# A change to a kernel

A Trainium2 kernel in raw Bass. Each change is traced through the code before it is run; then its result is given, and at the end why.

## The inputs

From the reference program:

~~~python
kernel_name = 'mk_gnn_ffn_d1_gnn_r64_30b0cf'
~~~

The reference program's inputs, by name, type and shape:

~~~text
x: float32 [20000, 512]
src: int32 [10000]
dst: int32 [10000]
L0_gnn_Wl0: float32 [512, 512]
L0_gnn_bl0: float32 [512]
L0_gnn_Wr0: float32 [512, 512]
L0_gnn_br0: float32 [512]
L0_gnn_att0: float32 [4, 128]
L0_gnn_bias0: float32 [512]
L0_gnn_Wl1: float32 [512, 512]
L0_gnn_bl1: float32 [512]
L0_gnn_Wr1: float32 [512, 512]
L0_gnn_br1: float32 [512]
L0_gnn_att1: float32 [4, 128]
L0_gnn_bias1: float32 [512]
L0_ffn_gfc1_w: float32 [512, 512]
L0_ffn_gfc1_b: float32 [512]
L0_ffn_gfc2_w: float32 [8, 512]
L0_ffn_gfc2_b: float32 [8]
L0_ffn_W1: float32 [32, 512]
L0_ffn_b1: float32 [32]
L0_ffn_W2: float32 [512, 32]
L0_ffn_b2: float32 [512]
L0_ffn_ln_g: float32 [512]
L0_ffn_ln_b: float32 [512]
L0_ffn_tv_W1: float32 [8, 32, 512]
L0_ffn_tv_b1: float32 [8, 32]
L0_ffn_tv_W2: float32 [8, 512, 32]
L0_ffn_tv_b2: float32 [8, 512]
L0_ffn_tv_ln_g: float32 [8, 512]
L0_ffn_tv_ln_b: float32 [8, 512]
~~~

## The kernel

This version passes the check below. Parts that the changes do not touch are left out, as marked.

~~~python
import numpy as np
from contextlib import ExitStack
import concourse.bass as bass
from concourse import mybir
F32 = mybir.dt.float32
F32R = mybir.dt.float32r
BF16 = mybir.dt.bfloat16
I32 = mybir.dt.int32
U32 = mybir.dt.uint32
ALU = mybir.AluOpType
ACT = mybir.ActivationFunctionType
AX = mybir.AxisListType
P = 128
U = 6
LEAD = U
D = 512
H = 4
C = D // H
# ... lines 19 to 24 stand in the diff
MERGE = 0.03
BIG = 1e30
SKIP = 32768.0
class Tile:
    def __init__(self, i, u, rows):
        self.i, self.u, self.rows = i, u, rows
        self.t = i * U + u
        self.t_b = u % 2
    def ready(self):
        return self.t + (LEAD + 1)
    def before(self, n):
        return self.t + (LEAD + 1 - n)
def run_tiles(eng, n_rows, steps, peel=0):
    full, rest = divmod(n_rows, P)
    n = full + (rest > 0)
    most = max(a for _, a in steps)
    loops = (full - most - peel) // U
    def static(t):
        return Tile(t // U, t % U, P if t < full else rest)
    for k in range(most):
        for step, ahead in steps:
            if k >= most - ahead:
                step(static(k - (most - ahead)))
    for t in range(peel):
        for step, ahead in steps:
            step(static(t + ahead))
    with eng.Fori(0, loops) as i:
        for u in range(U):
            for step, ahead in steps:
                step(Tile(i + (u + peel + ahead) // U, (u + peel + ahead) % U, P))
    for t in range(peel + loops * U, n):
        for step, ahead in steps:
            if t + ahead < n:
                step(static(t + ahead))
def build(nc, x, src, dst, w, out):
    N, E = x.shape[0], src.shape[0]
    n_tiles = -(-N // P)
# ... lines 62 to 64 left out
    def sb(name, shape, dt=F32):
        return ctx.enter_context(nc.sbuf_tensor(name, shape, dt))
    xl_table = nc.dram_tensor("xl_table", [N, D], F32, kind="Internal")
    xr_table = nc.dram_tensor("xr_table", [N, D], F32, kind="Internal")
    state = nc.dram_tensor("state", [N, SW], F32, kind="Internal")
    x1_table = nc.dram_tensor("x1_table", [N, D], F32, kind="Internal")
    with ctx:
# ... lines 72 to 75 left out
        earlier = sb("earlier", [P, P])
        ones = sb("ones", [P, 1])
        head_rows = sb("head_rows", [H, H, P])
        eps = sb("eps", [P, 1])
        unit_bias = sb("unit_bias", [33, D], F32R)
        bias_ones = sb("bias_ones", [33, P], F32R)
        src_i = sb("src_i", [P, e_tiles], I32)
        dst_i = sb("dst_i", [P, e_tiles], I32)
# ... lines 84 to 93 stand in the diff
        xin = sb("xin", [P, U, D])
        sin = sb("sin", [P, U, SW])
        xlS = sb("xlS", [P, U, SW])
        xrS = sb("xrS", [P, U, D])
        nrm = sb("nrm", [P, 2, D])
        hiT = sb("hiT", [P, 2, KC, P], F32R)
        loT = sb("loT", [P, 2, KC, P], F32R)
# ... lines 101 to 105 left out
        st6 = sb("st6", [P, 2, 6])
        mv = sb("mv", [P, 2, 2])
        rs4 = sb("rs4", [P, 2, H])
        banks = [ctx.enter_context(nc.psum_tensor(f"bank{i}", [P, D], F32)) for i in range(8)]
        rows_gathered = [ctx.enter_context(nc.semaphore(f"rows_gathered{u}")) for u in range(U)]
        state_gathered = [ctx.enter_context(nc.semaphore(f"state_gathered{b}")) for b in range(2)]
        state_scattered = ctx.enter_context(nc.semaphore("state_scattered"))
        g = dict(N=N, E=E, n_tiles=n_tiles, e_full=e_full, e_rest=e_rest, e_tiles=e_tiles, w=w,
# ... lines 114 to 120 stand in the diff
        constants(nc, src, dst, w, g)
        for layer in range(2):
            transform(nc, layer, x, g)
            edge_pass(nc, layer, g)
        gate(nc, x, g)
        merge(nc, w, g)
        ffn(nc, out, g)
# ... lines 128 to 133 left out
def phase_semaphores(nc, c, name, products, slots=()):
    s = {p: c.enter_context(nc.semaphore(f"{name}_{p}")) for p in products.split()}
    for p in slots:
        s[p] = [c.enter_context(nc.semaphore(f"{name}_{p}{u}")) for u in range(U)]
    c.callback(lambda: clear(nc, [q for v in s.values() for q in (v if type(v) is list else [v])]))
    return s
# ... lines 140 to 148 left out
def split_high(act, g, names, loaded, done):
    n = len(names)
    act.wait_ge(loaded, 16 * n)
    act.copy(g["whi"][:, 0:n, :, :], g["wraw"][:, 0:n, :, :]).then_inc(done, 1)
def split_low(dve, g, names, high, done):
    n = len(names)
    dve.wait_ge(high, 1)
    dve.tensor_tensor(g["wlo"][:, 0:n, :, :], g["wraw"][:, 0:n, :, :], g["whi"][:, 0:n, :, :].bitcast(F32),
                      ALU.subtract).then_inc(done, 1)
    dve.wait_ge(done, 1)
def multiply_split(pe, g, ps, b, n, r, more=False):
    for c in range(KC):
# ... lines 161 to 163 left out
        last = pe.matmul(ps[0:r, :], lo, g["whi"][:, n, c, :], start=False, stop=(c == KC - 1 and not more))
    return last
def constants(nc, src, dst, w, g):
    vectors = g["vectors"]
    e_full, e_rest, E = g["e_full"], g["e_rest"], src.shape[0]
    ident, earlier, head_rows, unit_bias = g["ident"], g["earlier"], g["head_rows"], g["unit_bias"]
    src_i, dst_i, dst_f = g["src_i"], g["dst_i"], g["dst_f"]
    half = NE // 2
    tv = {"ln_g": g["xin"][:, 0:half, :], "ln_b": g["xlS"][:, 0:half, 0:D]}
    part = {"ln_g": g["za"], "ln_b": g["zb"]}
    first = ("Wl0", "Wr0")
    with ExitStack() as c:
        loaded, edges_loaded, rows_loaded, bias_loaded, w_loaded, w_high, w_low, built, zeroed, chain, read = own = [
            c.enter_context(nc.semaphore(n)) for n in
# ... lines 178 to 180 left out
        block = c.enter_context(nc.Block())
        @block.sync
        def _(sp):
            load_weights(sp, g, first, w_loaded)
            for k, t in vectors.items():
                sp.dma_start(t[:, :], bcast(w[k])).then_inc(loaded, 16)
            for row in (0, 32):
                sp.dma_start(g["scr"][row:row + 1, 0, :], w["gfc1_b"].rearrange("(a d) -> a d", a=1)).then_inc(bias_loaded, 16)
            sp.wait_ge(loaded, 16 * len(vectors))
        @block.scalar
        def _(act):
# ... lines 192 to 198 left out
            for r in range(2):
                if r:
                    act.wait_ge(read, 1)
                for k in ("ln_g", "ln_b"):
                    act.dma_start(tv[k], w["tv_" + k][r * half:(r + 1) * half, :].rearrange("(a e) d -> a e d", a=1)
                                  .to_broadcast([P, half, D])).then_inc(rows_loaded, 16)
                if r == 0:
                    split_high(act, g, first, w_loaded, w_high)
            act.wait_ge(rows_loaded, 16 * 4)
        @block.gpsimd
        def _(pool):
# ... lines 210 to 215 left out
            pool.affine_select(out=earlier[:, :], in_=earlier[:, :], compare_op=ALU.is_gt, fill=0.0, base=0,
                               pattern=[[-1, P]], channel_multiplier=1).then_inc(built, 1)
            pool.affine_select(out=head_rows[:, :, :], in_=head_rows[:, :, :], compare_op=ALU.is_equal, fill=0.0, base=0,
                               pattern=[[-1, H], [0, P]], channel_multiplier=1).then_inc(built, 1)
            pool.wait_ge(built, 3)
        @block.vector
# ... lines 222 to 228 stand in the diff
            dve.memset(g["bias_ones"][:, :].bitcast(F32), 0.0).then_inc(chain, 1)
            dve.wait_ge(chain, 2)
            for row in (0, 32):
                dve.memset(g["bias_ones"][row:row + 1, :].bitcast(F32), 1.0)
            dve.wait_ge(built, 3)
            dve.tensor_copy(g["ident16"][:, :], ident[:, :])
# ... lines 235 to 238 left out
            dve.wait_ge(loaded, 16 * len(vectors))
# ... lines 240 to 245 left out
            dve.tensor_tensor(unit_bias[32:33, :], g["scr"][32:33, 0, :], unit_bias[32:33, :].bitcast(F32),
                              ALU.subtract).then_inc(chain, 1)
            n += 2
            for r in range(2):
                dve.wait_ge(rows_loaded, 16 * 2 * (r + 1))
                for k in ("ln_g", "ln_b"):
                    for e in range(half):
                        dve.tensor_tensor(tv[k][:, e, :], tv[k][:, e, :], vectors[k][:, :], ALU.subtract).then_inc(chain, 1)
                        n += 1
                        dve.wait_ge(chain, n)
                        if r == 0 and e == 0:
                            dve.tensor_copy(part[k][:, 0, :], tv[k][:, e, :]).then_inc(chain, 1)
                        else:
                            dve.tensor_tensor(part[k][:, 0, :], part[k][:, 0, :], tv[k][:, e, :], ALU.add).then_inc(chain, 1)
# ... lines 260 to 262 left out
                if r == 0:
                    split_low(dve, g, first, w_high, w_low)
            for k in ("ln_g", "ln_b"):
                dve.scalar_tensor_tensor(vectors[k][:, :], part[k][:, 0, :], MERGE, vectors[k][:, :],
                                         ALU.mult, ALU.add).then_inc(chain, 1)
                n += 1
            dve.wait_ge(chain, n)
def moments_of(dve, sem, k, source, stats, out_mv):
    dve.bn_stats(stats, source).then_inc(sem["stats"], 1)
    dve.wait_ge(sem["stats"], k.ready())
    dve.sem_inc(sem["apart"], 1)
    dve.bn_aggr(out_mv, stats).then_inc(sem["aggregated"], 1)
def deviation(act, sem, k, out_mv, eps):
    act.wait_ge(sem["aggregated"], k.ready())
    act.activation(out_mv[:, 1:2], out_mv[:, 1:2], ACT.Sqrt, bias=eps[0:k.rows, :]).then_inc(sem["scale"], 1)
def normalise(dve, sem, k, source, out_mv, normed):
    dve.wait_ge(sem["scale"], k.ready())
    dve.reciprocal(out_mv[:, 1:2], out_mv[:, 1:2]).then_inc(sem["inverted"], 1)
    dve.wait_ge(sem["inverted"], k.ready())
    return dve.tensor_scalar(normed, source, out_mv[:, 0:1], out_mv[:, 1:2], ALU.subtract, ALU.mult)
def copy_high(act, s, g, k, ps):
    act.wait_ge(s["transposed"], k.ready())
    act.wait_ge(s["multiplied"], k.before(2))
    act.copy(g["hiT"][:, k.t_b, :, 0:k.rows], chunks(ps)[:, :, 0:k.rows]).then_inc(s["high"], 1)
def take_low(dve, s, g, k, ps):
    dve.wait_ge(s["high"], k.ready())
    dve.tensor_tensor(g["loT"][:, k.t_b, :, 0:k.rows], chunks(ps)[:, :, 0:k.rows],
                      g["hiT"][:, k.t_b, :, 0:k.rows].bitcast(F32), ALU.subtract).then_inc(s["low"], 1)
def transpose_tile(pe, s, g, k, ps, source, free):
    r = k.rows
    pe.wait_ge(s["normed"], k.ready())
    pe.wait_ge(s[free], k.before(2))
    for c in range(KC):
        last = pe.transpose(chunks(ps)[:, c, 0:r], source[:, c * P:(c + 1) * P], g["ident"][0:r, 0:r])
    last.then_inc(s["transposed"], 1)
def chunks(ap):
    return ap[:, :].rearrange("p (c n) -> p c n", c=KC)
def heads(ap):
    return ap.rearrange("p (h c) -> p h c", h=H)
def transform(nc, layer, x, g):
    N = g["N"]
    bl, br, att = (g["vectors"][f"{v}{layer}"] for v in ("bl", "br", "att"))
    bias = g["vectors"]["bias0"]
    xin, sin, nrm, xlS, xrS = (g[k] for k in ("xin", "sin", "nrm", "xlS", "xrS"))
    za, zb, zc, scr, mn, st6, mv, rs4 = (g[k] for k in ("za", "zb", "zc", "scr", "mn", "st6", "mv", "rs4"))
    table, xr_table, state, banks = g["xl_table"], g["xr_table"], g["state"], g["banks"]
    psT, psL, psR = banks[0:2], banks[2:4], banks[4:6]
    own = ("stats aggregated scale inverted" if layer == 0 else
           "inverse features negatives exps positives")
    with ExitStack() as c:
        s = phase_semaphores(nc, c, f"t{layer}", own + " apart saved normed transposed high low lmul multiplied "
                             "xl xr z lrelu product logit", ("loaded", "stored"))
        block = c.enter_context(nc.Block())
        @block.gpsimd
        def _(pool):
            lead(pool, s)
            def add(k):
# ... lines 320 to 323 left out
                pool.tensor_tensor(za[0:r, b, :], xlS[0:r, k.u, 0:D], xrS[0:r, k.u, :], ALU.add).then_inc(s["z"], 1)
            run_tiles(pool, N, [(add, 0)])
        @block.sync
        def _(sp):
            def store(k):
# ... lines 329 to 331 left out
                sp.dma_start(table[bass.ds(k.t * P, r), :], xlS[0:r, k.u, 0:D]).then_inc(s["stored"][k.u], 16)
                sp.dma_start(xr_table[bass.ds(k.t * P, r), :], xrS[0:r, k.u, :]).then_inc(s["stored"][k.u], 16)
                sp.wait_ge(s["logit"], k.ready())
                sp.dma_start(state[bass.ds(k.t * P, r), :], xlS[0:r, k.u, :]).then_inc(s["stored"][k.u], 16)
            def confirm(k):
                sp.wait_ge(s["stored"][k.u], k.i * 48 + 48)
                sp.sem_inc(s["saved"], 1)
            run_tiles(sp, N, [(store, 1), (confirm, 0)])
# ... lines 340 to 342 left out
        def _(dve):
            dve.memset(xlS[:, :, D:D + H], 1.0)
            def measure(k):
                r, b = k.rows, k.t_b
                dve.wait_ge(s["loaded"][k.u], k.i * 16 + 16)
                dve.wait_ge(s["normed"], k.before(2))
                moments_of(dve, s, k, xin[0:r, k.u, :], st6[0:r, b, :], mv[0:r, b, :])
            def norm(k):
                r, b = k.rows, k.t_b
                dve.wait_ge(s["transposed"], k.before(2))
                normalise(dve, s, k, xin[0:r, k.u, :], mv[0:r, b, :], nrm[0:r, b, :]).then_inc(s["normed"], 1)
            def features(k):
                r, b = k.rows, k.t_b
                dve.wait_ge(s["loaded"][k.u], k.i * 16 + 16)
                dve.reciprocal(rs4[0:r, b, :], sin[0:r, k.u, D:D + H]).then_inc(s["inverse"], 1)
                dve.wait_ge(s["inverse"], k.ready())
                dve.wait_ge(s["normed"], k.before(2))
                for h in range(H):
                    last = dve.scalar_tensor_tensor(scr[0:r, b, h * C:(h + 1) * C], sin[0:r, k.u, h * C:(h + 1) * C],
                                                    rs4[0:r, b, h:h + 1], bias[0:r, h * C:(h + 1) * C],
                                                    ALU.mult, ALU.add)
                last.then_inc(s["features"], 1)
            def elu(k):
# ... lines 366 to 369 left out
                dve.scalar_tensor_tensor(nrm[0:r, b, :], mn[0:r, b, :], -1.0, scr[0:r, b, :],
                                         ALU.add, ALU.add).then_inc(s["normed"], 1)
            def low(k):
                dve.wait_ge(s["multiplied"], k.before(2))
                take_low(dve, s, g, k, psT[k.t_b])
            def evacuate(k):
                r, b = k.rows, k.t_b
                dve.wait_ge(s["saved"], k.before(U))
                dve.wait_ge(s["z"], k.before(U))
                dve.wait_ge(s["lmul"], k.ready())
                dve.tensor_tensor(xlS[0:r, k.u, 0:D], psL[b][0:r, :], bl[0:r, :], ALU.add).then_inc(s["xl"], 1)
                dve.wait_ge(s["multiplied"], k.ready())
                dve.tensor_tensor(xrS[0:r, k.u, :], psR[b][0:r, :], br[0:r, :], ALU.add).then_inc(s["xr"], 1)
            def logit(k):
                r, b = k.rows, k.t_b
                dve.wait_ge(s["z"], k.ready())
                self_logit(dve, s, k, za, zb, zc, att, xlS[0:r, k.u, D + H:SW])
            first = [(measure, 5), (norm, 4)] if layer == 0 else [(features, 5), (elu, 4)]
            run_tiles(dve, N, first + [(low, 3), (evacuate, 1), (logit, 0)])
        @block.scalar
        def _(act):
            def root(k):
                deviation(act, s, k, mv[0:k.rows, k.t_b, :], g["eps"])
            def parts(k):
                r, b = k.rows, k.t_b
                act.wait_ge(s["features"], k.ready())
                act.wait_ge(s["normed"], k.before(2))
                act.activation(mn[0:r, b, :], scr[0:r, b, :], ACT.Relu, scale=-1.0).then_inc(s["negatives"], 1)
                act.wait_ge(s["negatives"], k.ready())
                act.activation(mn[0:r, b, :], mn[0:r, b, :], ACT.Exp, scale=-1.0).then_inc(s["exps"], 1)
                act.activation(scr[0:r, b, :], scr[0:r, b, :], ACT.Relu).then_inc(s["positives"], 1)
            def high(k):
                copy_high(act, s, g, k, psT[k.t_b])
            def load(k):
                r = k.rows
                act.wait_ge(s["normed"] if layer == 0 else s["features"], k.before(U))
                if layer == 0:
                    act.dma_start(xin[0:r, k.u, :], x[bass.ds(k.t * P, r), :]).then_inc(s["loaded"][k.u], 16)
                else:
                    act.dma_start(sin[0:r, k.u, :], state[bass.ds(k.t * P, r), :]).then_inc(s["loaded"][k.u], 16)
            run_tiles(act, N, [(load, 6), (high, 3), (root if layer == 0 else parts, 5)])
        @block.tensor
        def _(pe):
            def transposes(k):
                transpose_tile(pe, s, g, k, psT[k.t_b], nrm[0:k.rows, k.t_b, :], "low")
            def multiply(k):
                r, b = k.rows, k.t_b
                pe.wait_ge(s["low"], k.ready())
# ... lines 418 to 432 left out
def edge_pass(nc, layer, g):
    N, E = g["N"], g["E"]
# ... lines 435 to 437 left out
    za, zb, zc, nrm = (g[k] for k in ("za", "zb", "zc", "nrm"))
    src_i, dst_i, dst_f = g["src_i"], g["dst_i"], g["dst_f"]
    banks, ident, ident16, earlier, head_rows = (g[k] for k in ("banks", "ident", "ident16", "earlier", "head_rows"))
    table, xr_table, state = g["xl_table"], g["xr_table"], g["state"]
    psF, psO, psB, psL = banks[0], banks[1], banks[2], banks[5]
# ... lines 443 to 451 left out
    with ExitStack() as c:
        def sb(name, shape, dt=F32):
            return c.enter_context(nc.sbuf_tensor(f"{name}{layer}", shape, dt))
        w_loaded, w_high, w_low = own = [c.enter_context(nc.semaphore(f"{n}{layer}"))
# ... lines 456 to 487 left out
        def _(pool):
# ... lines 489 to 494 left out
                pool.sem_inc(s["apart"], 1)
# ... lines 496 to 499 left out
            def add(k):
# ... lines 501 to 507 left out
            def fetch(k):
# ... lines 509 to 514 left out
                pool.sem_inc(s["apart"], 1)
                pool.indirect_dma_start(old[0:r, k.u, :], None, state[:, :],
                                        bass.IndirectOffsetOnAxis(getc[0:r, k.u, :].bitcast(U32), 0),
                                        bounds_check=N - 1, oob_is_err=False).then_inc(got_state[k.t_b], 16)
            def put(k):
# ... lines 520 to 525 left out
                pool.sem_inc(s["apart"], 1)
# ... lines 527 to 532 left out
        def _(dve):
            def index(k):
# ... lines 535 to 537 left out
                dve.tensor_copy(dstc[0:r, k.u, :], dst_i[0:r, bass.ds(k.t, 1)]).then_inc(s["index"], 1)
            def equal(k):
# ... lines 540 to 546 left out
                dve.wait_ge(s["first"], k.before(1))
                if is_first(k):
                    dve.memset(passed[:, k.u, :], 0.0).then_inc(s["passed"], 1)
                else:
                    dve.tensor_scalar(passed[:, k.u, 0:r], psD[b][:, 0:r], dst_f[:, bass.ds(k.t - 1, 1)],
                                      firsts[:, (k.u - 1) % U, :], ALU.is_equal, ALU.mult).then_inc(s["passed"], 1)
                dve.wait_ge(s["eq"], k.ready())
                dve.wait_ge(s["duplicates"], k.before(2))
                dve.tensor_tensor(tri[0:r, b, 0:r], eq[0:r, k.u, 0:r], earlier[0:r, 0:r], ALU.mult).then_inc(s["ordered"], 1)
                dve.wait_ge(s["ordered"], k.ready())
                dve.tensor_reduce(dup[0:r, b, :], tri[0:r, b, 0:r], AX.X, ALU.add).then_inc(s["duplicates"], 1)
                dve.wait_ge(s["duplicates"], k.ready())
                dve.tensor_scalar(putf[0:r, b, :], dup[0:r, b, :], SKIP, dst_f[0:r, bass.ds(k.t, 1)],
                                  ALU.mult, ALU.add).then_inc(s["scatter_float"], 1)
                dve.tensor_scalar(firsts[0:r, k.u, :], dup[0:r, b, :], 0.0, None, ALU.is_equal).then_inc(s["first"], 1)
                dve.wait_ge(s["scatter_float"], k.ready())
                dve.tensor_copy(putc[0:r, k.u, :], putf[0:r, b, :]).then_inc(s["scatter"], 1)
            def route(k):
                r, b = k.rows, k.t_b
                dve.wait_ge(s["passed_any"], k.ready())
                dve.tensor_scalar(getf[0:r, b, :], psA[b][0:r, :], SKIP, dst_f[0:r, bass.ds(k.t, 1)],
                                  ALU.mult, ALU.add).then_inc(s["fetch_float"], 1)
                dve.tensor_scalar(absent[0:r, k.u, :], psA[b][0:r, :], -1.0, 1.0, ALU.mult, ALU.add).then_inc(s["absent"], 1)
# ... lines 570 to 576 left out
            def peak(k):
# ... lines 578 to 581 left out
                dve.tensor_tensor(prob[0:r, k.u, :], lg[0:r, k.u, :], pk[0:r, k.u, :], ALU.subtract).then_inc(s["shifted"], 1)
            def fold(k):
                r, b = k.rows, k.t_b
                dve.wait_ge(got_state[b], k.i * (8 * U) + (16 * (k.u // 2) + 16 + got_base[b]))
                if not is_first(k):
                    dve.wait_ge(s["forwarded"], k.ready())
                    dve.scalar_tensor_tensor(old[0:r, k.u, D:SW], old[0:r, k.u, D:SW], absent[0:r, k.u, :],
                                             psFs[0:r, :], ALU.mult, ALU.add).then_inc(s["small"], 1)
# ... lines 590 to 592 left out
                dve.tensor_tensor(new[0:r, b, D + H:SW], old[0:r, k.u, D + H:SW], pk[0:r, k.u, :], ALU.max).then_inc(s["folded"], 1)
                dve.wait_ge(s["folded"], k.ready())
                dve.tensor_tensor(df[0:r, b, 0, :], old[0:r, k.u, D + H:SW], new[0:r, b, D + H:SW], ALU.subtract)
                dve.tensor_tensor(df[0:r, b, 1, :], pk[0:r, k.u, :], new[0:r, b, D + H:SW], ALU.subtract).then_inc(s["diffs"], 1)
                if not is_first(k):
                    dve.scalar_tensor_tensor(old[0:r, k.u, 0:D], old[0:r, k.u, 0:D], absent[0:r, k.u, :],
                                             psF[0:r, :], ALU.mult, ALU.add).then_inc(s["selected"], 1)
                else:
                    dve.sem_inc(s["selected"], 1)
            def accumulate(k):
# ... lines 603 to 605 left out
                dve.tensor_tensor(s4[0:r, b, :], psS[0:r, :], df[0:r, b, 1, :], ALU.mult)
                dve.tensor_tensor(new[0:r, b, D:D + H], old[0:r, k.u, D:D + H], df[0:r, b, 0, :], ALU.mult).then_inc(s["sums_scaled"], 1)
                dve.wait_ge(s["sums_scaled"], k.ready())
                dve.tensor_tensor(new[0:r, b, D:D + H], new[0:r, b, D:D + H], s4[0:r, b, :], ALU.add).then_inc(s["snew"], 1)
                dve.wait_ge(s["rescaled"], k.ready())
                for h in range(H):
                    last = dve.scalar_tensor_tensor(new[0:r, b, h * C:(h + 1) * C], psO[0:r, h * C:(h + 1) * C],
                                                    df[0:r, b, 1, h:h + 1], new[0:r, b, h * C:(h + 1) * C],
                                                    ALU.mult, ALU.add)
                last.then_inc(s["onew"], 1)
            run_tiles(dve, E, [(fold, 0), (equal, 4), (route, 3), (accumulate, 0), (logit, 3), (peak, 2), (index, 6)], peel=1)
            split_low(dve, g, following, w_high, w_low)
        @block.scalar
        def _(act):
            def spread(k):
                r, b = k.rows, k.t_b
                act.wait_ge(s["rowT"], k.before(2))
                act.activation(dstb[0:r, b, :], dst_f[0:r, bass.ds(k.t, 1)].to_broadcast([r, P]), ACT.Copy).then_inc(s["spread"], 1)
            def hide(k):
# ... lines 625 to 627 left out
                act.activation(mask[0:r, k.u, 0:r], eq[0:r, k.u, 0:r], ACT.Copy, scale=BIG, bias=-BIG).then_inc(s["mask"], 1)
            def transposed_logits(k):
# ... lines 630 to 632 left out
                act.copy(lgT[:, b, 0:r], psL[0:H, 0:r]).then_inc(s["rowsT"], 1)
            def weigh(k):
# ... lines 635 to 639 left out
                for h in range(H):
                    last = act.activation(nrm[0:r, b, h * C:(h + 1) * C], xlG[0:r, k.u, h * C:(h + 1) * C], ACT.Copy,
                                          scale=prob[0:r, k.u, h:h + 1])
                last.then_inc(s["weighted"], 1)
            def factors(k):
# ... lines 645 to 649 left out
                for h in range(H):
                    last = act.activation(new[0:r, b, h * C:(h + 1) * C], old[0:r, k.u, h * C:(h + 1) * C], ACT.Copy,
                                          scale=df[0:r, b, 0, h:h + 1])
                last.then_inc(s["rescaled"], 1)
            run_tiles(act, E, [(spread, 5), (factors, 0), (weigh, 1), (hide, 4), (transposed_logits, 3)], peel=1)
            split_high(act, g, following, w_loaded, w_high)
        @block.tensor
        def _(pe):
            def rows(k):
                r, b = k.rows, k.t_b
                pe.wait_ge(s["spread"], k.ready())
# ... lines 661 to 665 left out
            def logits_across(k):
# ... lines 667 to 669 left out
                pe.transpose(psL[0:H, 0:r], lg[0:r, k.u, :], ident[0:r, 0:r]).then_inc(s["logitT"], 1)
            def everywhere(k):
# ... lines 672 to 675 left out
                pe.matmul(heads(psB[0:r, :])[:, :, 0:r], ident16[0:r, 0:r],
                          mask[0:r, k.u, 0:r].unsqueeze(1).to_broadcast([r, H, r]), start=True, stop=False)
                for h in range(H):
                    last = pe.matmul(psB[0:r, h * P:h * P + r], head_rows[:, h, 0:r], lgT[:, b, 0:r],
                                     start=False, stop=(h == H - 1))
                last.then_inc(s["everywhere"], 1)
# ... lines 682 to 694 left out
            def sums(k):
# ... lines 696 to 698 left out
                pe.matmul(psO[0:r, :], eq[0:r, k.u, 0:r], nrm[0:r, b, :], start=True, stop=True)
                pe.matmul(psS[0:r, :], eq[0:r, k.u, 0:r], prob[0:r, k.u, :], start=True, stop=True).then_inc(s["summed"], 1)
            run_tiles(pe, E, [(nodes_passed, 4), (rows, 5), (forward, 1), (sums, 1), (logits_across, 3), (everywhere, 3)], peel=1)
def gate(nc, x, g):
    N = g["N"]
    bias = g["vectors"]["bias1"]
    xin, sin, nrm, x1 = g["xin"], g["sin"], g["nrm"], g["xrS"]
    za, scr, st6, mv, rs4, moments, unit_sum = (g[k] for k in ("za", "scr", "st6", "mv", "rs4", "moments", "unit_sum"))
# ... lines 707 to 713 stand in the diff
        def _(pool):
            lead(pool, s)
            def add_bias(k):
                r, b = k.rows, k.t_b
                pool.wait_ge(s["loaded"][k.u], k.i * 32 + 32)
                pool.wait_ge(s["x1"], k.before(2))
                pool.tensor_tensor(scr[0:r, b, :], xin[0:r, k.u, :], bias[0:r, :], ALU.add).then_inc(s["biased"], 1)
            def accumulate(k):
                r, b = k.rows, k.t_b
# ... lines 723 to 729 stand in the diff
                r = k.rows
                sp.wait_ge(s["x1"], k.ready())
                sp.dma_start(x1_table[bass.ds(k.t * P, r), :], x1[0:r, k.u, :]).then_inc(s["stored"][k.u], 16)
            def confirm(k):
                sp.wait_ge(s["stored"][k.u], k.i * 16 + 16)
                sp.sem_inc(s["saved"], 1)
            run_tiles(sp, N, [(store, 1), (confirm, 0)])
            for u in range(U):
# ... lines 738 to 747 stand in the diff
                for h in range(H):
                    last = dve.scalar_tensor_tensor(x1[0:r, k.u, h * C:(h + 1) * C], sin[0:r, k.u, h * C:(h + 1) * C],
# ... lines 750 to 772 stand in the diff
                r, b = k.rows, k.t_b
                act.wait_ge(s["multiplied"], k.ready())
                act.wait_ge(s["added"], k.before(2))
                act.activation(za[0:r, b, :], psG[b][0:r, :], ACT.Relu).then_inc(s["units"], 1)
            def load(k):
                r = k.rows
                act.wait_ge(s["x1"], k.before(U))
# ... lines 780 to 786 stand in the diff
                transpose_tile(pe, s, g, k, psT[k.t_b], nrm[0:k.rows, k.t_b, :], "low")
            def multiply(k):
                r, b = k.rows, k.t_b
                pe.wait_ge(s["low"], k.ready())
                pe.wait_ge(s["units"], k.before(2))
# ... lines 792 to 813 stand in the diff
        gated = c.enter_context(nc.semaphore("gate_product"))
        chain = c.enter_context(nc.semaphore("merge_chain"))
        c.callback(lambda: clear(nc, [loaded, summed, spread_s, gated, chain]))
        block = c.enter_context(nc.Block())
        @block.sync
# ... lines 819 to 834 stand in the diff
                last = pe.matmul(banks[0][:, cc:cc + 1], unit_sum[:, cc * P:(cc + 1) * P], ones[:, 0:1],
# ... lines 836 to 842 stand in the diff
            last.then_inc(gated, 1)
        @block.vector
        def _(dve):
            n = 0
            def link(ins):
                nonlocal n
# ... lines 849 to 875 stand in the diff
            lead(pool, s)
            def affine(k):
                r, b = k.rows, k.t_b
                pool.wait_ge(s["loaded"][k.u], k.i * 16 + 16)
                pool.wait_ge(s["final"], k.before(2))
# ... lines 881 to 887 stand in the diff
                r = k.rows
                sp.wait_ge(s["final"], k.ready())
                sp.dma_start(out[bass.ds(k.t * P, r), :], outS[0:r, k.u, 0:D]).then_inc(s["stored"][k.u], 16)
            def confirm(k):
                sp.wait_ge(s["stored"][k.u], k.i * 16 + 16)
                sp.sem_inc(s["saved"], 1)
            run_tiles(sp, N, [(store, 1), (confirm, 0)])
            for u in range(U):
# ... lines 896 to 908 stand in the diff
                dve.wait_ge(s["scaled"], k.before(2))
                dve.tensor_tensor(za[0:r, b, :], psO[b][0:r, :], nrm[0:r, k.u, :], ALU.add).then_inc(s["result"], 1)
                dve.wait_ge(s["result"], k.ready())
                moments_of(dve, s, k, za[0:r, b, :], st6[0:r, b, :], mv[0:r, b, :])
            def centre(k):
                r, b = k.rows, k.t_b
                normalise(dve, s, k, za[0:r, b, :], mv[0:r, b, :], za[0:r, b, :]).then_inc(s["centred"], 1)
            def final(k):
                r, b = k.rows, k.t_b
                dve.wait_ge(s["scaled"], k.ready())
# ... lines 919 to 927 stand in the diff
                act.wait_ge(s["first"], k.before(2))
                act.copy(nrmT[:, b, :].rearrange("p (c n) -> p c n", c=KC)[:, :, 0:r],
                         psT[b][:, :].rearrange("p (c n) -> p c n", c=KC)[:, :, 0:r]).then_inc(s["featT"], 1)
            def units(k):
# ... lines 932 to 938 stand in the diff
                r = k.rows
# ... lines 940 to 946 stand in the diff
                r, b = k.rows, k.t_b
                pe.wait_ge(s["normed"], k.ready())
                pe.wait_ge(s["featT"], k.before(2))
                for c in range(KC):
                    last = pe.transpose(psT[b][:, c * P:c * P + r], nrm[0:r, k.u, c * P:(c + 1) * P], ident[0:r, 0:r])
                last.then_inc(s["transposed"], 1)
            def first(k):
                r, b = k.rows, k.t_b
# ... lines 955 to 969 stand in the diff
    nc = bacc.Bacc("TRN2", target_bir_lowering=False, num_devices=1)
    flat = {
        "x": a["x"], "src": a["src"], "dst": a["dst"],
        "gfc1T": np.asarray(a["L0_ffn_gfc1_w"]).T, "gfc1_b": a["L0_ffn_gfc1_b"],
        "gfc2T": np.asarray(a["L0_ffn_gfc2_w"]).T, "gfc2_b": a["L0_ffn_gfc2_b"],
        "W1T": np.asarray(a["L0_ffn_W1"]).T, "b1": a["L0_ffn_b1"],
        "W2T": np.asarray(a["L0_ffn_W2"]).T, "b2": a["L0_ffn_b2"],
        "ln_g": a["L0_ffn_ln_g"], "ln_b": a["L0_ffn_ln_b"],
        "tv_W1T": np.asarray(a["L0_ffn_tv_W1"]).transpose(2, 0, 1),
        "tv_b1T": np.asarray(a["L0_ffn_tv_b1"]).T,
        "tv_W2T": np.asarray(a["L0_ffn_tv_W2"]).transpose(2, 0, 1),
        "tv_b2": a["L0_ffn_tv_b2"], "tv_ln_g": a["L0_ffn_tv_ln_g"], "tv_ln_b": a["L0_ffn_tv_ln_b"],
    }
    for v in ("Wl", "bl", "Wr", "br", "bias"):
# ... lines 984 to 997 left out
~~~

## The check

Each version is built for the chip and then run in the instruction-level simulator with its race detector on. The run must end, and the outputs must be finite and agree with the reference within bounds. A version can fail by a data race, a semaphore race, a deadlock, NaN or inf, wrong values, a read of memory that it has not written, or a refusal by the build. The simulator fills memory that was never written with NaN and refuses most reads of bytes that still belong to an earlier tile.

## Change 1, to the kernel above

~~~diff
--- before.py
+++ after.py
@@ -19,6 +19,7 @@
 KC = D // P
 SW = D + 2 * H
 F = 32
+FS = 3 * F + 2
 NE = 8
 SLOPE = 0.2
 EPS = 1e-5
@@ -84,10 +85,10 @@
         dst_f = sb("dst_f", [P, e_tiles])
         moments = sb("moments", [P, n_tiles, 2])
         unit_sum = sb("unit_sum", [P, D])
-        w1m = sb("w1m", [P, KC, F])
-        w2m = sb("w2m", [F + 1, D])
-        b1m = sb("b1m", [F, 1])
-        hidden = sb("hidden", [F + 1, 3, P])
+        w1m = sb("w1m", [P, KC, 3, F])
+        b1m = sb("b1m", [3 * F, 1])
+        w2parts = sb("w2parts", [FS, D], F32R)
+        hidden = sb("hidden", [FS, 2, P], F32R)
         wraw = sb("wraw", [P, 2, KC, D])
         whi = sb("whi", [P, 2, KC, D], F32R)
         wlo = sb("wlo", [P, 2, KC, D], F32R)
@@ -114,7 +115,7 @@
                  xl_table=xl_table, xr_table=xr_table, state=state, x1_table=x1_table, wraw=wraw, whi=whi, wlo=wlo,
                  vectors=vectors, ident=ident, eps=eps, earlier=earlier, head_rows=head_rows, ident16=ident16,
                  unit_bias=unit_bias, bias_ones=bias_ones, src_i=src_i, dst_i=dst_i, dst_f=dst_f, ones=ones,
-                 moments=moments, unit_sum=unit_sum, w1m=w1m, w2m=w2m, b1m=b1m, hidden=hidden,
+                 moments=moments, unit_sum=unit_sum, w1m=w1m, w2parts=w2parts, b1m=b1m, hidden=hidden,
                  xin=xin, sin=sin, nrm=nrm, hiT=hiT, loT=loT, xlS=xlS, xrS=xrS, za=za, zb=zb, zc=zc, scr=scr, mn=mn,
                  st6=st6, mv=mv, rs4=rs4, banks=banks, rows_gathered=rows_gathered,
                  state_gathered=state_gathered, state_scattered=state_scattered)
@@ -222,7 +223,7 @@
         def _(dve):
             dve.memset(g["eps"][:, :], EPS)
             dve.memset(g["ones"][:, :], 1.0)
-            dve.memset(g["hidden"][F:F + 1, :, :], 1.0)
+            dve.memset(g["hidden"][3 * F:FS, :, :].bitcast(F32), 1.0)
             dve.memset(g["unit_sum"][:, :], 0.0)
             dve.memset(g["sin"][:, :, :], 0.0)
             dve.memset(unit_bias[:, :].bitcast(F32), 0.0).then_inc(chain, 1)
@@ -707,7 +708,7 @@
     banks, state, x1_table = g["banks"], g["state"], g["x1_table"]
     psT, psG = banks[0:2], banks[2:4]
     with ExitStack() as c:
-        s = phase_semaphores(nc, c, "g", "apart saved stats aggregated scale inverted inverse biased x1 normed "
+        s = phase_semaphores(nc, c, "g", "apart saved stats aggregated scale inverted shift kept inverse biased x1 normed "
                              "transposed high low multiplied units added", ("loaded", "stored"))
         block = c.enter_context(nc.Block())
         @block.gpsimd
@@ -723,7 +724,7 @@
                 pool.wait_ge(s["units"], k.ready())
                 pool.wait_ge(s["added"], k.before(1))
                 pool.tensor_tensor(unit_sum[0:r, :], unit_sum[0:r, :], za[0:r, b, :], ALU.add).then_inc(s["added"], 1)
-            run_tiles(pool, N, [(add_bias, 6), (accumulate, 1)])
+            run_tiles(pool, N, [(add_bias, 5), (accumulate, 0)])
         @block.sync
         def _(sp):
             def store(k):
@@ -738,10 +739,13 @@
                 sp.wait_ge(s["stored"][u], 16 * len(range(u, g["n_tiles"], U)))
         @block.vector
         def _(dve):
+            def inverse(k):
+                r, b = k.rows, k.t_b
+                dve.wait_ge(s["loaded"][k.u], k.i * 32 + 32)
+                dve.wait_ge(s["x1"], k.before(2))
+                dve.reciprocal(rs4[0:r, b, :], sin[0:r, k.u, D:D + H]).then_inc(s["inverse"], 1)
             def residual(k):
                 r, b = k.rows, k.t_b
-                dve.wait_ge(s["loaded"][k.u], k.i * 32 + 32)
-                dve.reciprocal(rs4[0:r, b, :], sin[0:r, k.u, D:D + H]).then_inc(s["inverse"], 1)
                 dve.wait_ge(s["inverse"], k.ready())
                 dve.wait_ge(s["biased"], k.ready())
                 dve.wait_ge(s["saved"], k.before(U))
@@ -750,23 +754,37 @@
                                                     rs4[0:r, b, h:h + 1], scr[0:r, b, h * C:(h + 1) * C],
                                                     ALU.mult, ALU.add)
                 last.then_inc(s["x1"], 1)
+            def measure(k):
                 dve.wait_ge(s["x1"], k.ready())
                 dve.wait_ge(s["normed"], k.before(2))
-                moments_of(dve, s, k, x1[0:r, k.u, :], st6[0:r, b, :], mv[0:r, b, :])
-            def norm(k):
-                r, b = k.rows, k.t_b
-                dve.wait_ge(s["transposed"], k.before(2))
-                normalise(dve, s, k, x1[0:r, k.u, :], mv[0:r, b, :], nrm[0:r, b, :])
+                dve.wait_ge(s["kept"], k.before(2))
+                moments_of(dve, s, k, x1[0:k.rows, k.u, :], st6[0:k.rows, k.t_b, :], mv[0:k.rows, k.t_b, :])
+            def invert(k):
+                r, b = k.rows, k.t_b
+                dve.wait_ge(s["scale"], k.ready())
+                dve.reciprocal(mv[0:r, b, 1:2], mv[0:r, b, 1:2]).then_inc(s["inverted"], 1)
+                dve.wait_ge(s["inverted"], k.ready())
+                dve.scalar_tensor_tensor(mv[0:r, b, 0:1], mv[0:r, b, 0:1], -1.0, mv[0:r, b, 1:2],
+                                         ALU.mult, ALU.mult).then_inc(s["shift"], 1)
+            def keep(k):
+                r, b = k.rows, k.t_b
+                dve.wait_ge(s["shift"], k.ready())
                 dve.tensor_copy(moments[0:r, bass.ds(k.t, 1), :].rearrange("p a b -> p (a b)"),
-                                mv[0:r, b, :]).then_inc(s["normed"], 1)
+                                mv[0:r, b, :]).then_inc(s["kept"], 1)
             def low(k):
                 dve.wait_ge(s["multiplied"], k.before(2))
                 take_low(dve, s, g, k, psT[k.t_b])
-            run_tiles(dve, N, [(residual, 5), (norm, 4), (low, 3)])
+            run_tiles(dve, N, [(invert, 3), (residual, 4), (keep, 3), (low, 2), (measure, 4), (inverse, 5)])
         @block.scalar
         def _(act):
             def root(k):
                 deviation(act, s, k, mv[0:k.rows, k.t_b, :], g["eps"])
+            def norm(k):
+                r, b = k.rows, k.t_b
+                act.wait_ge(s["shift"], k.ready())
+                act.wait_ge(s["transposed"], k.before(2))
+                act.activation(nrm[0:r, b, :], x1[0:r, k.u, :], ACT.Identity, scale=mv[0:r, b, 1:2],
+                               bias=mv[0:r, b, 0:1]).then_inc(s["normed"], 1)
             def high(k):
                 copy_high(act, s, g, k, psT[k.t_b])
             def units(k):
@@ -780,7 +798,7 @@
                 act.wait_ge(s["biased"], k.before(U))
                 act.dma_start(sin[0:r, k.u, :], state[bass.ds(k.t * P, r), :]).then_inc(s["loaded"][k.u], 16)
                 act.dma_start(xin[0:r, k.u, :], x[bass.ds(k.t * P, r), :]).then_inc(s["loaded"][k.u], 16)
-            run_tiles(act, N, [(load, 6), (root, 5), (high, 3), (units, 1)])
+            run_tiles(act, N, [(load, 6), (norm, 3), (high, 2), (units, 0), (root, 4)])
         @block.tensor
         def _(pe):
             def transposes(k):
@@ -792,22 +810,26 @@
                 multiply_split(pe, g, psG[b], b, 0, r, more=True)
                 pe.matmul(psG[b][0:r, :], g["bias_ones"][:, 0:r], g["unit_bias"][:, :],
                           start=False, stop=True).then_inc(s["multiplied"], 1)
-            run_tiles(pe, N, [(transposes, 3), (multiply, 2)])
+            run_tiles(pe, N, [(transposes, 2), (multiply, 1)])
 def merge(nc, w, g):
     N = g["N"]
     banks, ones, unit_sum = g["banks"], g["ones"], g["unit_sum"]
-    w1m, w2m, b1m = g["w1m"], g["w2m"], g["b1m"]
+    w1m, w2parts, b1m = g["w1m"], g["w2parts"], g["b1m"]
     with ExitStack() as c:
         def sb(name, shape):
             return c.enter_context(nc.sbuf_tensor(name, shape, F32))
         tv1 = sb("tv1", [P, KC, NE, F])
-        tv2 = sb("tv2", [F + 1, NE, D])
-        tvb1 = sb("tvb1", [F, NE])
+        w2m = sb("w2m", [FS, D])
+        tv2 = sb("tv2", [FS, NE, D])
+        tvb1 = sb("tvb1", [3 * F, NE])
+        high = c.enter_context(nc.sbuf_tensor("w2_high", [FS, D], F32R))
+        is_low = sb("is_low", [FS, 1])
         gfc2T = sb("gfc2T_sb", [P, KC, NE])
         gfc2b = sb("gfc2b_sb", [P, NE])
         mean = sb("mean", [P, KC])
         spread = sb("mean_spread", [P, KC, P])
         gv = sb("gv", [P, NE])
+        loads = KC + 3 + 4 * 3 + 2 * 2
         loaded = c.enter_context(nc.semaphore("merge_loaded"))
         summed = c.enter_context(nc.semaphore("units_summed"))
         spread_s = c.enter_context(nc.semaphore("mean_spread"))
@@ -819,16 +841,18 @@
         def _(sp):
             for cc in range(KC):
                 sp.dma_start(tv1[:, cc, :, :], w["tv_W1T"][cc * P:(cc + 1) * P, :, :]).then_inc(loaded, 16)
-            sp.dma_start(w1m[:, :, :], w["W1T"].rearrange("(c p) f -> p c f", p=P)).then_inc(loaded, 16)
-            sp.dma_start(tv2[0:F, :, :], w["tv_W2T"]).then_inc(loaded, 16)
-            sp.dma_start(tv2[F:F + 1, :, :], w["tv_b2"].rearrange("(a e) d -> a e d", a=1)).then_inc(loaded, 16)
-            sp.dma_start(w2m[0:F, :], w["W2T"]).then_inc(loaded, 16)
-            sp.dma_start(w2m[F:F + 1, :], w["b2"].rearrange("(a d) -> a d", a=1)).then_inc(loaded, 16)
-            sp.dma_start(tvb1[:, :], w["tv_b1T"]).then_inc(loaded, 16)
-            sp.dma_start(b1m[:, :], w["b1"].rearrange("(f a) -> f a", a=1)).then_inc(loaded, 16)
+            sp.dma_start(w1m[:, :, 0, :], w["W1T"].rearrange("(c p) f -> p c f", p=P)).then_inc(loaded, 16)
+            for q in range(0, 3 * F, F):
+                sp.dma_start(tv2[q:q + F, :, :], w["tv_W2T"]).then_inc(loaded, 16)
+                sp.dma_start(w2m[q:q + F, :], w["W2T"]).then_inc(loaded, 16)
+                sp.dma_start(tvb1[q:q + F, :], w["tv_b1T"]).then_inc(loaded, 16)
+                sp.dma_start(b1m[q:q + F, :], w["b1"].rearrange("(f a) -> f a", a=1)).then_inc(loaded, 16)
+            for q in (3 * F, 3 * F + 1):
+                sp.dma_start(tv2[q:q + 1, :, :], w["tv_b2"].rearrange("(a e) d -> a e d", a=1)).then_inc(loaded, 16)
+                sp.dma_start(w2m[q:q + 1, :], w["b2"].rearrange("(a d) -> a d", a=1)).then_inc(loaded, 16)
             sp.dma_start(gfc2T[:, :, :], w["gfc2T"].rearrange("(c p) e -> p c e", p=P)).then_inc(loaded, 16)
             sp.dma_start(gfc2b[:, :], bcast(w["gfc2_b"])).then_inc(loaded, 16)
-            sp.wait_ge(loaded, 16 * (KC + 9))
+            sp.wait_ge(loaded, 16 * loads)
         @block.tensor
         def _(pe):
             for cc in range(KC):
@@ -836,7 +860,7 @@
                                  start=True, stop=True)
             last.then_inc(summed, 1)
             pe.wait_ge(spread_s, 1)
-            pe.wait_ge(loaded, 16 * (KC + 9))
+            pe.wait_ge(loaded, 16 * loads)
             for cc in range(KC):
                 last = pe.matmul(banks[1][:, 0:NE], spread[:, cc, :], gfc2T[:, cc, :],
                                  start=(cc == 0), stop=(cc == KC - 1))
@@ -849,27 +873,36 @@
                 n += 1
                 ins.then_inc(chain, 1)
                 dve.wait_ge(chain, n)
+            link(dve.memset(is_low[:, :], 0.0))
+            link(dve.memset(is_low[2 * F:FS, :], -1.0))
+            link(dve.memset(is_low[3 * F:3 * F + 1, :], 0.0))
             dve.wait_ge(summed, 1)
             link(dve.tensor_scalar(mean[:, :], banks[0][:, 0:KC], 1.0 / N, None, ALU.mult))
             dve.tensor_copy(spread[:, :, :], mean[:, :].unsqueeze(2).to_broadcast([P, KC, P])).then_inc(spread_s, 1)
             dve.wait_ge(gated, 1)
             link(dve.tensor_tensor(gv[:, :], banks[1][:, 0:NE], gfc2b[:, :], ALU.add))
-            dve.wait_ge(loaded, 16 * (KC + 9))
+            dve.wait_ge(loaded, 16 * loads)
             for e in range(NE):
-                for to, tv, r in ((w1m[:, :, :], tv1[:, :, e, :], P), (w2m[:, :], tv2[:, e, :], F + 1),
-                                  (b1m[:, :], tvb1[:, e:e + 1], F)):
+                for to, tv, r in ((w1m[:, :, 0, :], tv1[:, :, e, :], P), (w2m[:, :], tv2[:, e, :], FS),
+                                  (b1m[:, :], tvb1[:, e:e + 1], 3 * F)):
                     link(dve.scalar_tensor_tensor(to, tv, gv[0:r, e:e + 1], to, ALU.mult, ALU.add))
+            for q in (1, 2):
+                dve.tensor_copy(w1m[:, :, q, :], w1m[:, :, 0, :])
+            link(dve.tensor_copy(high[:, :], w2m[:, :]))
+            link(dve.scalar_tensor_tensor(w2parts[:, :], high[:, :].bitcast(F32), is_low[:, :], w2m[:, :],
+                                          ALU.mult, ALU.add))
 def ffn(nc, out, g):
     N = g["N"]
     x1, nrm, nrmT = g["xin"], g["xrS"], g["scr"]
     za, zb, zc, outS, st6, moments, mv = (g[k] for k in ("za", "zb", "zc", "xlS", "st6", "moments", "mv"))
     lng, lnb = g["vectors"]["ln_g"], g["vectors"]["ln_b"]
-    w1m, w2m, b1m, hidden = g["w1m"], g["w2m"], g["b1m"], g["hidden"]
+    w1m, w2parts, b1m, hidden = g["w1m"], g["w2parts"], g["b1m"], g["hidden"]
     banks, ident, x1_table = g["banks"], g["ident"], g["x1_table"]
     psT, psH, psO = banks[0:2], banks[2:4], banks[4:6]
     with ExitStack() as c:
-        s = phase_semaphores(nc, c, "f", "apart saved normed transposed featT first hidden second result stats aggregated scale inverted centred "
+        s = phase_semaphores(nc, c, "f", "apart saved normed transposed featT first units full hidden second result stats aggregated scale inverted centred "
                    "shift scaled final", ("loaded", "stored"))
+        full = c.enter_context(nc.sbuf_tensor("units_full", [2 * F, 2, P], F32))
         block = c.enter_context(nc.Block())
         @block.gpsimd
         def _(pool):
@@ -881,7 +914,7 @@
                 pool.tensor_tensor(zb[0:r, b, :], x1[0:r, k.u, :], lnb[0:r, :], ALU.add).then_inc(s["shift"], 1)
                 pool.wait_ge(s["centred"], k.ready())
                 pool.tensor_tensor(zc[0:r, b, :], za[0:r, b, :], lng[0:r, :], ALU.mult).then_inc(s["scaled"], 1)
-            run_tiles(pool, N, [(affine, 0)])
+            run_tiles(pool, N, [(affine, 1)])
         @block.sync
         def _(sp):
             def store(k):
@@ -896,13 +929,16 @@
                 sp.wait_ge(s["stored"][u], 16 * len(range(u, g["n_tiles"], U)))
         @block.vector
         def _(dve):
-            def norm(k):
-                r = k.rows
-                dve.wait_ge(s["loaded"][k.u], k.i * 16 + 16)
-                dve.wait_ge(s["result"], k.before(U))
-                m = moments[0:r, bass.ds(k.t, 1), :].rearrange("p a b -> p (a b)")
-                dve.tensor_scalar(nrm[0:r, k.u, :], x1[0:r, k.u, :], m[:, 0:1], m[:, 1:2],
-                                  ALU.subtract, ALU.mult).then_inc(s["normed"], 1)
+            def low_units(k):
+                b, r = k.t_b, k.rows
+                low = slice(F, 2 * F)
+                dve.wait_ge(s["first"], k.ready())
+                dve.wait_ge(s["hidden"], k.before(2))
+                dve.tensor_scalar(full[low, b, 0:r], psH[b][low, 0:r], b1m[low, 0:1], 0.0, ALU.add, ALU.max).then_inc(s["full"], 1)
+                dve.wait_ge(s["full"], k.ready())
+                dve.wait_ge(s["units"], k.ready())
+                dve.tensor_tensor(hidden[low, b, 0:r], full[low, b, 0:r], hidden[low, b, 0:r].bitcast(F32),
+                                  ALU.subtract).then_inc(s["hidden"], 1)
             def result(k):
                 r, b = k.rows, k.t_b
                 dve.wait_ge(s["second"], k.ready())
@@ -919,9 +955,16 @@
                 dve.wait_ge(s["shift"], k.ready())
                 dve.wait_ge(s["saved"], k.before(U))
                 dve.tensor_tensor(outS[0:r, k.u, 0:D], zb[0:r, b, :], zc[0:r, b, :], ALU.add).then_inc(s["final"], 1)
-            run_tiles(dve, N, [(norm, 5), (result, 1), (centre, 0), (final, 0)])
+            run_tiles(dve, N, [(final, 0), (centre, 1), (result, 2), (low_units, 3)])
         @block.scalar
         def _(act):
+            def norm(k):
+                r = k.rows
+                act.wait_ge(s["loaded"][k.u], k.i * 16 + 16)
+                act.wait_ge(s["result"], k.before(U))
+                m = moments[0:r, bass.ds(k.t, 1), :].rearrange("p a b -> p (a b)")
+                act.activation(nrm[0:r, k.u, :], x1[0:r, k.u, :], ACT.Identity, scale=m[:, 1:2],
+                               bias=m[:, 0:1]).then_inc(s["normed"], 1)
             def copy_transposed(k):
                 r, b = k.rows, k.t_b
                 act.wait_ge(s["transposed"], k.ready())
@@ -932,7 +975,7 @@
                 r, b = k.rows, k.t_b
                 act.wait_ge(s["first"], k.ready())
                 act.wait_ge(s["second"], k.before(2))
-                act.activation(hidden[0:F, b, 0:r], psH[b][0:F, 0:r], ACT.Relu, bias=b1m[:, 0:1]).then_inc(s["hidden"], 1)
+                act.activation(hidden[0:3 * F, b, 0:r], psH[b][0:3 * F, 0:r], ACT.Relu, bias=b1m[:, 0:1]).then_inc(s["units"], 1)
             def spread(k):
                 deviation(act, s, k, mv[0:k.rows, k.t_b, :], g["eps"])
             def load(k):
@@ -940,7 +983,7 @@
                 act.wait_ge(s["shift"], k.before(U))
                 act.wait_ge(s["normed"], k.before(U))
                 act.dma_start(x1[0:r, k.u, :], x1_table[bass.ds(k.t * P, r), :]).then_inc(s["loaded"][k.u], 16)
-            run_tiles(act, N, [(load, 6), (copy_transposed, 3), (units, 2), (spread, 1)])
+            run_tiles(act, N, [(load, 6), (copy_transposed, 4), (units, 3), (norm, 5), (spread, 2)])
         @block.tensor
         def _(pe):
             def transposes(k):
@@ -955,15 +998,15 @@
                 pe.wait_ge(s["featT"], k.ready())
                 pe.wait_ge(s["hidden"], k.before(2))
                 for c in range(KC):
-                    last = pe.matmul(psH[b][0:F, 0:r], w1m[:, c, :], nrmT[:, b, c * P:c * P + r],
+                    last = pe.matmul(psH[b][0:3 * F, 0:r], w1m[:, c, :, :].rearrange("p a f -> p (a f)"), nrmT[:, b, c * P:c * P + r],
                                      start=(c == 0), stop=(c == KC - 1))
                 last.then_inc(s["first"], 1)
             def second(k):
                 r, b = k.rows, k.t_b
                 pe.wait_ge(s["hidden"], k.ready())
                 pe.wait_ge(s["result"], k.before(2))
-                pe.matmul(psO[b][0:r, :], hidden[:, b, 0:r], w2m[:, :], start=True, stop=True).then_inc(s["second"], 1)
-            run_tiles(pe, N, [(transposes, 4), (first, 3), (second, 2)])
+                pe.matmul(psO[b][0:r, :], hidden[:, b, 0:r], w2parts[:, :], start=True, stop=True).then_inc(s["second"], 1)
+            run_tiles(pe, N, [(second, 2), (first, 4), (transposes, 5)])
 def kernel(**a):
     import concourse.bacc as bacc
     from concourse.bass_utils import run_bass_kernel_spmd
~~~

### Trace

1. The diff, hunk by hunk.
- `FS = 3*F+2` = 98.
- `w1m` becomes [P,KC,3,F], `b1m` [96,1], new `w2parts` [98,D] F32R, `hidden` [98,2,P] F32R; the dictionary follows.
- `constants`: memset of `hidden[96:98]` through `.bitcast(F32)`.
- `gate`: new semaphores `shift`, `kept`; DVE split into `inverse`, `residual`, `measure`, `invert`, `keep`; `norm` moves to ScalarE; aheads change.
- `merge`: `w2m`, `tv2`, `tvb1` grow; new `high`, `is_low`; `loads` replaces `KC + 9`; triple loads; three memsets, two `w1m` copies, `w2parts`.
- `ffn`: new semaphores `units`, `full`, tensor `full`; `norm` moves to ScalarE; new DVE `low_units`; wider `first`, `second` on `w2parts`; aheads change.

2. The load count. The old constant was `KC + 9` = 13, and the printed old lines give 4 + 1 + 6 + 2 = 13. The new lines give 4 + 1 + 12 + 4 + 2 = 23, and `loads` = 4 + 3 + 12 + 4 = 23. The counts agree, so every wait needs all DMAs.

3. Counting convention. `ready()` = t+7 is met once tile t's increment lands, given a lead of 6. `before(n)` is met by tile t−n. `lead` is not printed; it receives `s`, which holds the new names.

4. Gate, deadlock. Write tile = trip j + ahead. DVE trip j: invert(j+3), residual(j+4), keep(j+3), low(j+2), measure(j+4), inverse(j+5). ACT: load(j+6), norm(j+3), high(j+2), units(j), root(j+4). PE: transposes(j+2), multiply(j+1).
- invert(j+3) needs root(j+3), last in ACT trip j−1, which needs measure(j+3) in DVE trip j−1.
- residual(j+4) needs add_bias(j+4) in pool trip j−1. That waits on x1(j+2), DVE trip j−2, and follows accumulate(j−2).
- low(j+2) needs multiply(j), PE trip j−1, and high(j+2), ACT trip j. Before it ACT runs load(j+6) (x1(j), long done) and norm(j+3), which needs `shift` from invert, first in DVE trip j, and transposed(j+1). high(j+2) needs transposes(j+2), which needs normed(j+2), ACT trip j−1, and low(j).
- measure(j+4) needs normed(j+2) and kept(j+2), both from trip j−1.
- units(j) needs added(j−2), pool trip j−2.
- Prologue: DVE `most` = 5 gives k=0 inverse(0); k=1 residual(0), measure(0), inverse(1); k=2 invert(0). The order is the steady one truncated, and every edge points backwards or earlier in the trip.

5. Gate, buffers.
- `rs4[b]`: inverse(t) waits `x1` before(2), the increment of the last reader, residual(t−2).
- `mv[b]`: the last readers of tile t−2 are ACT norm and DVE keep; measure waits on `normed` and `kept` before(2). The shift `-mean * rstd` follows the `inverted` wait; norm and keep wait on `shift`.
- `st6[b]`: bn_aggr(t−2) precedes scale, shift and normed(t−2), which measure waits on.
- `x1[u]`: residual(t) overwrites the slot that ACT norm(t−6) read. Only `saved` is waited on directly, but measure(t−1), earlier on DVE, waited normed(t−3). That covers it.
- `nrm[b]`: `transposed` before(2) moved with norm.
- Values: x·rstd − mean·rstd equals the old formula, and `moments` now holds (shift, scale), matching `scale=m[:, 1:2], bias=m[:, 0:1]` in `ffn`.

6. Merge operands. `is_low[64:98]` starts at partition 64 with 34 rows, `is_low[96:97]` at 96. The result is 0 on rows 0..63 and 96, −1 on 64..95 and 97. Each memset is linked. The `w1m` copies read slot 0 after the last linked update and write slots 1 and 2; the following linked `high` copy sits behind them in the DVE queue. `w2parts` = high·is_low + w2m: W (rounded on write) on rows 0..63 and 96, W − high on 64..95 and 97. All inputs start at partition 0. Paired with `hidden` (high, low, high, ones, ones) the product is hi·Whi + lo·Whi + hi·Wlo + b2hi + b2lo, which is right. All 98 rows of `hidden` have a writer: memset 96..97, ACT 0..95. `tv2` stays 16 KiB per partition; `w2m` and `high` add 4 KiB; the total cannot be formed from the printed lines.

7. FFN, deadlock. PE trip j: second(j+2), first(j+4), transposes(j+5). ACT: load(j+6), copy_transposed(j+4), units(j+3), norm(j+5), spread(j+2). DVE: final(j), centre(j+1), result(j+2), low_units(j+3). Pool: affine(j+1).
- second(j+2) needs hidden(j+2), DVE trip j−1, and result(j).
- first(j+4) needs featT(j+4), ACT trip j, after load(j+6), which waits shift(j) from pool trip j−1, and hidden(j+2).
- units(j+3) needs first(j+3), PE trip j−1, and second(j+1).
- result(j+2) needs second(j+2) and scaled(j), from affine(j), which needs centre(j), trip j−1.
- low_units(j+3) needs units(j+3), and ACT reaches it without waiting on DVE trip j. spread(j+2) comes after, needing result(j+2).
- affine(j+1) waits final(j−1) and centred(j+1). No cycle appears.

8. FFN, SBUF ordering. `mv[b]`: result(t) follows scaled(t−2), which follows centred(t−2). `full[b]`: `hidden` before(2). `hidden[32:64]`: ACT writes, DVE reads after `units` ready; ACT's next write waits `second` before(2), which followed hidden(t−2). `nrm[u]`: norm keeps the `result` before(U) wait. Both SBUF inputs of the subtract start at partition 32.

9. FFN, the bank `psH[b]`. The write side is closed: `first` waits `hidden` before(2), and `hidden` is raised only after `full` and `units` of that tile. The question is the two readers of one tile.
- ACT: `act.activation(hidden[0:3 * F, b, 0:r], psH[b][0:3 * F, 0:r], ...)` after `first` ready and `second` before(2). It covers quadrants 0, 1, 2.
- DVE: `dve.tensor_scalar(full[low, b, 0:r], psH[b][low, 0:r], ...)` after `first` ready and `hidden` before(2). It covers partitions 32..63, quadrant 1, of the same bank.
- `dve.wait_ge(s["units"], k.ready())` stands after that read, not before it.
- Tile 0, bank 2: DVE's first step is low_units(0). It waits first ≥ 7 and hidden ≥ 5, which the lead meets. ACT's units(0) waits first ≥ 7 and second ≥ 5. One increment releases both.
- Middle trip: does result(t−1), just ahead on DVE, imply units(t)? It needs second(t−1), hence hidden(t−1) and units(t−1) only. In the other direction, units(t) follows second(t−2), hence full(t−2) only. Tile t's reads are unordered both ways, through the last tile.
- The Trainium skill, "PSUM — Partial Sum Buffer", states that two different engines on one bank and quadrant at once collide, a ScalarE read with a VectorE read included, and that colliding readers get wrong data. In the old code ACT was the only reader of `psH`.

10. Weighing. Counts, shapes, values and deadlock checks close in steps 2 to 8. Build refusal over the float32r operands or space has no support in the printed lines. The one open fault is step 9: ScalarE and VectorE read bank `psH[b]`, quadrant 1, with no semaphore between them, on every tile from tile 0 of `ffn`. The missing order does not depend on the schedule. The doubt is whether the detector flags a read against a read; the skill counts it as a collision. The forecast is a PSUM bank conflict reported as a data race.

Verdict before the run: it fails with a data race (chance of passing: 22 in 100).

### Result

The version failed with a data race.

~~~text
PsumBankConflict: PSUM bank conflict (core 0): Activation READ(bank2) and the earlier DVE READ(bank2) both use PSUM bank 2, partitions 32-63, and nothing orders them: the earlier instruction is DVE instruction #9848 and engine Activation is only synchronized with DVE instructions through #9847.
Prior Instruction I-10241 : DVE TensorScalarPtr wait:S[f_hidden]>=5 out=[dt.float32@units_full_set+8192:[[256, 32], [1, 128]]] in=[dt.float32@bank2_set+16384:[[512, 32], [1, 128]], dt.float32@b1m_set+32:[[1, 32], [1, 1]], 0] op0=AluOpType.add reverse0=False op1=AluOpType.max reverse1=False apply_transpose=False is_tensor_scalar_addr=False is_scalar_tensor_tensor=False is_tensor_tensor_scan=False negate_second_output=False  update:S[f_full]++1
Current Instruction I-10600 : ACT Activation wait:S[f_second]>=5 out=[dt.float32r@hidden_set:[[256, 96], [1, 128]]] in=[dt.float32@bank2_set:[[512, 96], [1, 128]], dt.float32@b1m_set:[[1, 96], [1, 1]], 1, 0] func=ActivationFunctionType.Relu  update:S[f_units]++1
~~~

## Trying a fix

Step 9 found this fault. The prior instruction I-10241 is `low_units(0)` on DVE and the current I-10600 is `units(0)` on Activation; both read bank 2, partitions 32-63, waiting for `f_hidden` and `f_second` at 5. The existing `units` wait must precede DVE's bank read.

~~~diff
--- before.py
+++ after.py
@@ -935,7 +935,7 @@
                 dve.wait_ge(s["first"], k.ready())
                 dve.wait_ge(s["hidden"], k.before(2))
+                dve.wait_ge(s["units"], k.ready())
                 dve.tensor_scalar(full[low, b, 0:r], psH[b][low, 0:r], b1m[low, 0:1], 0.0, ALU.add, ALU.max).then_inc(s["full"], 1)
                 dve.wait_ge(s["full"], k.ready())
-                dve.wait_ge(s["units"], k.ready())
                 dve.tensor_tensor(hidden[low, b, 0:r], full[low, b, 0:r], hidden[low, b, 0:r].bitcast(F32),
                                   ALU.subtract).then_inc(s["hidden"], 1)
~~~

`units` counts the completion of ScalarE's read, so DVE's read of the same bank now follows it on every tile. The next `first` on that bank waits for `hidden`, which follows both reads. No new wait is added and ScalarE does not need `full` to raise `units`, so no cycle forms and no count or space changes. What remains is a later `ffn` fault that the stop at tile 0 hid. Chance of passing: 86 in 100.

The patched version passed the check.

The run confirms that `low_units` passes the check once the `units` wait precedes VectorE's bank read; the patched version was not run on a chip. The patch cures the fault: `units` counts the completion of ScalarE's read, and `first` is still covered through it. It gives up the overlap of the two reads of one tile. The kept `first` wait is now redundant. The "must" of the try is too strong: by the printed lines, a wait for `full` in `units` before ScalarE's read would order the two reads the other way round; that was not run. The later `ffn` fault that the try left open did not appear.

## Why change 1 failed

The deciding rule comes from the message and from the Trainium skill, "PSUM — Partial Sum Buffer", which agree: two engines on one bank and quadrant must be ordered, a read against a read included. In the passing kernel ScalarE was the only reader of `psH`, so no such order was needed.

A chip could be harmed (not run): by that page, two readers that overlap in time raise `PSUM_COLLISION` and mostly get wrong data, and in the failing version nothing but timing keeps them apart.

The trace in hindsight. Step 9 decided the case. One sentence of it is too strong: "One increment releases both." ScalarE reaches `units(0)` only after `copy_transposed(1)`, which waits for `transposes(1)`, and TensorE issues that after `first(0)`. So ScalarE is held longer than VectorE, but by nothing that follows the VectorE read, and the conclusion of the step stands. Step 3 rested on the unprinted `lead`, and step 6 could not form the space total. The result settles the doubt of step 10: the detector does flag a read against a read in PSUM. It also shows that the build accepted the float32r operands and the added space, since the run reached `ffn`. The patched version changes only `low_units`, and its pass supports the closed checks of steps 2 to 8 in the simulator.

To carry over. When a change lets a second engine read or write a PSUM bank, check that semaphores order the two engines' accesses, directly or through a chain of waits, wherever they touch the same 32-partition quadrant. A shared wait on the producing matmul orders each reader after TensorE, not after the other reader.
